# A change to a kernel

A Trainium2 kernel in raw Bass. Each change is traced through the code before it is run; then its result is given, and at the end why.

## The inputs

From the reference program:

~~~python
kernel_name = 'mk_flamingo_gated_d2_seqx_r4_c89df9'
~~~

The reference program's inputs, by name, type and shape:

~~~text
x: float32 [8, 112, 512]
ctx_512: float32 [8, 375, 128]
g_xattn: float32 [2]
g_ffn: float32 [2]
L0_xattn_Wq: float32 [2048, 512]
L0_xattn_w_kc_q: float32 [16, 128, 384]
L0_xattn_w_kc_kv: float32 [16, 128, 128]
L0_xattn_W_qr: float32 [16, 384, 64]
L0_xattn_W_kr: float32 [16, 128, 64]
L0_xattn_Wo: float32 [512, 2048]
L0_ffn_w1: float32 [2048, 512]
L0_ffn_b1: float32 [2048]
L0_ffn_w2: float32 [512, 2048]
L0_ffn_b2: float32 [512]
L1_xattn_Wq: float32 [2048, 512]
L1_xattn_w_kc_q: float32 [16, 128, 384]
L1_xattn_w_kc_kv: float32 [16, 128, 128]
L1_xattn_W_qr: float32 [16, 384, 64]
L1_xattn_W_kr: float32 [16, 128, 64]
L1_xattn_Wo: float32 [512, 2048]
L1_ffn_W0: float32 [2048, 512]
L1_ffn_bias0: float32 [2048]
L1_ffn_W1: float32 [512, 2048]
L1_ffn_bias1: float32 [512]
~~~

## The kernel

This version passes the check below. Parts that the changes do not touch are left out, as marked.

~~~python
from contextlib import ExitStack
import concourse.bass as bass
from concourse import mybir
ALU = mybir.AluOpType
ACT = mybir.ActivationFunctionType
AX_X = mybir.AxisListType.X
F32 = mybir.dt.float32
F16 = mybir.dt.float16
BF16 = mybir.dt.bfloat16
ds = bass.ds
P = 128
B, S, D = 8, 112, 512
L, DC = 375, 128
H, K, DCQ, R = 16, 128, 384, 64
F = 2048
T = B * S
NT = T // P
HALF = T // 2
LC, LP = 3, L // 3
LPAD = L + 1
DK = D // P
QK = DCQ // P
FK = F // P
PAIRS = H // 2
ABS_W = 512
N_ABS = 2 * D * F // (P * ABS_W)
WC = 4
W_SCALE = 64.0
M_SCALE = 1024.0
P_SCALE = 2.0 ** 14
KV_SCALE = 64.0
MAGIC = 1.5 * 2.0 ** 23
EPS = 1e-5
TURN, SCORES, EXPS, NORM = ("T",), ("X",), ("E",), ("N",)
# ... lines 35 to 48 stand in the diff
    [TURN, SCORES, ("S", 2), ("K", 4), ("W", 0)],
    [TURN, SCORES, ("S", 3), ("K", 5), ("M", 0)],
    [TURN, SCORES, ("S", 4), ("K", 6), ("F", 0)],
    [TURN, SCORES, ("S", 5), ("K", 7), ("R", 0), ("Q", 0)],
    [TURN, SCORES, ("S", 6), ("K", 0), ("U", 1)],
# ... lines 54 to 67 stand in the diff
    [TURN, ("S", 2), EXPS, ("K", 4)],
    [TURN, ("S", 3), EXPS, ("K", 5), ("M", 0)],
    [TURN, ("S", 4), EXPS, ("K", 6)],
    [TURN, ("S", 5), EXPS, ("K", 7), ("R", 0), ("Q", 0)],
    [TURN, ("S", 6), EXPS, ("K", 0), ("U", 1)],
# ... lines 73 to 86 stand in the diff
    [SCORES, TURN, ("S", 2), NORM, ("W", 0)],
    [SCORES, TURN, ("S", 3), NORM, ("M", 0)],
    [SCORES, TURN, ("S", 4), NORM],
    [SCORES, TURN, ("S", 5), NORM, ("R", 0), ("Q", 0)],
    [SCORES, TURN, ("S", 6), NORM, ("U", 1)],
    [SCORES, TURN, ("S", 7), NORM],
])
GPSIMD = ([
    [NORM, ("K", 2)],
    [*ropes(2, 2, 1), NORM, ("K", 3)],
    [*ropes(3, 2, 1), NORM, ("K", 4)],
    [NORM, ("K", 5)],
    [NORM, ("K", 6)],
    [*ropes(0, 2, 1), NORM, ("K", 7)],
    [*ropes(1, 2, 1), NORM, ("K", 0)],
    [NORM, ("K", 1)],
], [
    [NORM, ("K", 2)], [NORM, ("K", 3)], [NORM, ("K", 4)], [NORM, ("K", 5)],
    [NORM, ("K", 6)], [NORM, ("K", 7)], [NORM, ("K", 0)], [NORM, ("K", 1)],
])
MARKS = ("X", "T", "E", "N", "H", "L", "V")
SPLIT_KINDS = ("A", "C", "U", "M", "Q", "R")
def flamingo(nc, x_d, out_d, w, tab):
    with ExitStack() as ctx:
# ... lines 111 to 114 left out
        kvT = sb("kvT", [P, 2, B * L], F16)
# ... lines 116 to 134 left out
        def view(region, at, shape, dt):
# ... lines 136 to 139 left out
            v = region[:, at:at + words]
# ... lines 141 to 146 left out
            return v, at + words
        ctx_hi, a = view(arena, 0, [H, T], F16)
        ctx_lo, a = view(arena, a, [H, T], F16)
        u_hi, a = view(arena, a, [H, D], F16)
        u_lo, a = view(arena, a, [H, D], F16)
# ... lines 152 to 162 left out
        wqr, a = view(scratch, a, [QK, 2 * R], F32)
        wkr_hi, a = view(scratch, a, [2 * R], F16)
        wkr_lo, a = view(scratch, a, [2 * R], F16)
        w_sb, a = view(scratch, a, [2 * R], F32)
# ... lines 167 to 176 left out
        prob, a = view(scratch, a, [2, 2, L], F32)
# ... lines 178 to 210 left out
        def load_pair(sp, layer, q, free=None, names=()):
            order = ("qr", "kcq", "wq") if layer == 1 or free is not None else ("wq", "kcq", "qr")
            for n in names or order + ("kckv", "wo"):
                src = w[f"{n}{layer}"][ds(q, 1)]
                if free is not None:
                    free(n)
                if n == "qr":
                    for h in range(2):
                        sp.dma_start(raw_qr[h * R:(h + 1) * R, :],
                                     src[:, :, h, :].rearrange("a p n -> (a p) n"))\
                            .then_inc(raw_sems[layer][n], 16)
                    continue
                dst = {"wq": raw_wq, "kcq": raw_kcq if layer == 0 else raw_kcq[:, 0:2 * DCQ],
# ... lines 224 to 228 left out
                sp.dma_start(dst, src).then_inc(raw_sems[layer][n], 16)
# ... lines 230 to 254 left out
        def norm_apply(dve, m, t, x):
# ... lines 256 to 258 left out
            nc.vector.tensor_scalar(xn_sb[:, t % 2, :], x[:, t, :], n_mv[:, t, 0:1],
                                    n_rstd[:, t:t + 1], ALU.subtract,
# ... lines 261 to 274 left out
        def norm_low(dve, m, t, bank):
            dve.wait_ge(m.high, t + 1)
            nc.vector.tensor_tensor(xnT[:, 1, :, t * P:(t + 1) * P],
                                    ps[:, bank, :].rearrange("p (c n) -> p c n", c=DK),
                                    xnT[:, 0, :, t * P:(t + 1) * P],
                                    ALU.subtract).then_inc(m.low, 1)
# ... lines 281 to 295 left out
        def start_scalar(act):
# ... lines 297 to 302 left out
            act.dma_start(ropeq[0:R, 5, :], tab["ropeq"][R:P, 5, :]).then_inc(s_ropeq, 16)
            act.dma_start(ropeq[R:P, 5, :], tab["ropeq"][0:R, 5, :]).then_inc(s_ropeq, 16)
# ... lines 305 to 360 left out
        def kv_halves(act, b):
            act.wait_ge(kv_turned, b + 1)
            nc.scalar.activation(kvT[:, 0, b * L:(b + 1) * L], ps[:, 6 + b % 2, 0:L],
                                 ACT.Copy).then_inc(kv_high, 1)
        def kvn_high(act, b):
            act.wait_ge(kv_roped, b // 2 + 1)
            nc.scalar.activation(kvn_hi[0:LP, b:b + 2], kvn[0:LP, b:b + 2], ACT.Copy,
                                 scale=KV_SCALE).then_inc(kvn_halved, 1)
        def kvn_low(dve, b):
            dve.wait_ge(kvn_halved, b // 2 + 1)
            nc.vector.scalar_tensor_tensor(
                kvn_lo[0:LP, b:b + 2].rearrange("p b c d -> p (b c d)"),
                kvn[0:LP, b:b + 2].rearrange("p b c d -> p (b c d)"), KV_SCALE,
                kvn_hi[0:LP, b:b + 2].rearrange("p b c d -> p (b c d)"),
                ALU.mult, ALU.subtract).then_inc(kvn_split, 1)
        def kv_lows(dve, b):
            dve.wait_ge(kv_high, b + 1)
            nc.vector.tensor_tensor(kvT[:, 1, b * L:(b + 1) * L], ps[:, 6 + b % 2, 0:L],
                                    kvT[:, 0, b * L:(b + 1) * L],
                                    ALU.subtract).then_inc(kv_low, 1)
        asum = stat[:, 216:248]
        w_absed = sem("ternary_weights_abs")
        abs_loaded = [sem(f"ternary_part_loaded{i}") for i in range(2)]
        def attention(layer):
            groups = [g for slot in TENSOR[layer] for g in slot if g[0] not in MARKS]
            order = [g for g in groups if g[0] not in ("S", "K", "F")]
            groups = [g for g in groups if g[0] != "Q"]
            NG = len(order)
            at = {g: i for i, g in enumerate(order)}
            bank_of = {g: 2 + i % 4 for i, g in enumerate(groups)}
            bank_of.update({("Q", n): bank_of["F", n] for n in range(2) if layer == 1})
            N_THIS = at["C" if layer == 0 else "Q", 1] + 1
            this = order[:N_THIS]
            last_u = max((("U", 0), ("U", 1)), key=lambda g: (g in this, at[g]))
            split_order = [g for g in order if g[0] in SPLIT_KINDS]
            NS = len(split_order)
            split_at = {g: i for i, g in enumerate(split_order)}
            tag = f"l{layer}"
            raw = raw_sems[layer]
            split_hi = sem(f"{tag}_weights_high")
            split_lo = sem(f"{tag}_weights_low")
            group_done = sem(f"{tag}_group_done")
            group_high = sem(f"{tag}_group_high")
            group_out = sem(f"{tag}_group_out")
            rope_add = sem(f"{tag}_rope_sums") if layer == 0 else None
            swapped = sem(f"{tag}_rope_swapped") if layer == 0 else None
            last_add = sem(f"{tag}_rope_last_sums") if layer == 0 else None
            k_done = sem(f"{tag}_k_done")
            k_out = sem(f"{tag}_k_out")
            taken = sem(f"{tag}_taken")
            padded = sem(f"{tag}_padded")
            k_high = sem(f"{tag}_k_high")
            k_ready = sem(f"{tag}_k_ready")
            scores_done = sem(f"{tag}_scores_done")
            max_done = sem(f"{tag}_max_done")
            exp_done = sem(f"{tag}_exp_done")
            recip_done = sem(f"{tag}_recip_done")
            prob_done = sem(f"{tag}_prob_done")
            turn_done = sem(f"{tag}_transposed")
            turn_high = sem(f"{tag}_transposed_high")
            turn_out = sem(f"{tag}_transposed_out")
            sum_done = sem(f"{tag}_weighted_sum")
            sum_high = sem(f"{tag}_sum_high")
            sum_out = sem(f"{tag}_sum_out")
            def nth(q, per, k):
                return q * per + k + 1
            def nth_group(q, g):
                return nth(q, NG, at[g]) + (NG if g in this else 0)
            def nth_split(q, g):
                return nth(q, NS, split_at[g]) + (NS if g in this else 0)
            def batch(p, s, back):
                return (p, s - back) if s >= back else (p - 1, s - back + B)
            def is_batch(p):
                return not isinstance(p, int) or 0 <= p < PAIRS
            def first(p):
                return isinstance(p, int) and p < 0
            kv_behind = {5: (0, 1), 6: (2, 3, 4), 7: (5, 6, 7)}
            def runs(p, g):
                if g[0] == "S":
                    return is_batch(batch(p, g[1], 3)[0])
                return is_batch(pair_of(p, g))
            def pair_of(p, g):
                return p if g in this or (g[0] == "K" and g[1] >= 2) else p + 1
            def bank(p, g):
                return ps[:, bank_of[g], :]
            def sums_ps(s):
                return bank(0, ("S", s))[:, 0:2 * S].rearrange("p (h n) -> p h n", h=2)
            def wait_bank(eng, p, g):
                here = [x for x in groups if bank_of[x] == bank_of[g]]
                i = here.index(g) - 1
                while True:
                    it = p if i >= 0 else p - 1
                    if isinstance(it, int) and it < -1:
                        return
                    if runs(it, here[i]):
                        break
                    i -= 1
                last = here[i]
                if last[0] == "S":
                    pair, s = batch(it, last[1], 3)
                    eng.wait_ge(sum_out, nth(pair, B, s))
                elif last[0] == "K":
                    eng.wait_ge(k_out, nth(pair_of(it, last), B, last[1]))
                elif last[0] == "F":
                    eng.wait_ge(group_out, nth_group(pair_of(it, last), ("Q", last[1])))
                else:
                    eng.wait_ge(group_out, nth_group(pair_of(it, last), last))
# ... lines 468 to 470 left out
            c_scale = 1.0 if layer == 0 else 1.0 / M_SCALE
            def pieces(p, g):
                kind, n = g[0], g[1]
                src = bank(p, g)
                if kind == "A":
                    return src[:, 0:HALF], qhk_hi[:, n % 2, :], qhk_lo[:, n % 2, :], 1.0 / W_SCALE
                if kind in ("C", "Q"):
# ... lines 478 to 480 left out
                if kind == "R":
                    return src[:, 0:2 * R], wkr_hi, wkr_lo, W_SCALE
                return src, mq_hi, mq_lo, M_SCALE
            with nc.Block() as block:
                @block.sync
                def _(sp):
                    if layer == 0:
                        start_sync(sp)
                    def swap(p, u):
                        g = ("B", u, 2)
                        if not runs(p, g):
                            return
                        q = pair_of(p, g)
                        sp.wait_ge(group_out, nth_group(q, g))
                        sp.dma_start(turned[0:R, 2, :], unswapped[R:P]).then_inc(swapped, 16)
                        sp.dma_start(turned[R:P, 2, :], unswapped[0:R]).then_inc(swapped, 16)
                    def weights(q, *names):
                        def free(n):
                            if n == "qr":
                                sp.wait_ge(group_done, nth_group(q - 1, ("R", 0)))
                            elif n in ("kckv", "wo"):
                                sp.wait_ge(group_done, nth_group(q - 1, last_u))
                            elif layer == 0:
                                sp.wait_ge(split_lo, nth(q - 1, 2, 0 if n == "wq" else 1))
                            else:
                                sp.wait_ge(group_done,
                                           nth_group(q - 1, ("M" if n == "wq" else "W", 0)))
                        load_pair(sp, layer, q, free, names)
# ... lines 509 to 520 left out
                    if layer == 0:
# ... lines 522 to 530 left out
                def _(pe):
                    def scores(p, s):
                        pe.wait_ge(group_out, nth_group(p, ("C" if layer == 0 else "Q",
# ... lines 534 to 538 left out
                        for i, (a, b) in enumerate(((qr_hi, kr_hi), (qr_hi, kr_lo), (qr_lo, kr_hi))):
                            for hh in range(2):
                                rows = slice(hh * R, (hh + 1) * R)
                                last = nc.tensor.matmul(scores_ps[:, hh, 0:L], a[rows, s, :],
                                                        b[rows, s % 2, 0:L],
                                                        start=(i == 0), stop=(i == 2))
                        last.then_inc(scores_done, 1)
                    def keys(p, g):
                        q, b = pair_of(p, g), g[1]
                        wait_bank(pe, p, g)
                        pe.wait_ge(group_out, nth_group(q, ("R", 0)))
                        if layer == 0 and first(p):
                            pe.wait_ge(kv_low, b + 1)
                        for i, (v, j) in enumerate(((wkr_hi, 0), (wkr_hi, 1), (wkr_lo, 0))):
                            last = nc.tensor.matmul(bank(p, g)[:, 0:L], v,
                                                    kvT[:, j, b * L:(b + 1) * L],
# ... lines 555 to 565 left out
                    def weigh(it, slot):
                        p, s = batch(it, slot, 3)
                        pe.wait_ge(turn_out, nth(p, B, s) + 1)
                        if layer == 0 and isinstance(p, int) and p == 0:
# ... lines 570 to 575 left out
                                last = nc.tensor.matmul(bank(it, ("S", slot))[:, 0:2 * S],
                                                        kv[0:LP, s, c, :],
                                                        pr[0:LP, s % 2, cols],
                                                        start=(c == 0 and i == 0),
                                                        stop=(c == LC - 1 and i == 2))
# ... lines 581 to 591 left out
                    def group(p, g):
# ... lines 593 to 603 left out
                        if layer == 0 and first(p) and g == ("A", 0):
                            pe.wait_ge(n0.low, (HALF + P - 1) // P)
                        if kind == "A":
# ... lines 607 to 612 left out
                        if kind in ("F", "Q"):
                            pe.wait_ge(group_out, nth_group(q, ("M", 0)))
# ... lines 615 to 622 left out
                        if kind == "B":
                            pe.wait_ge(group_out, nth_group(q, ("A", n)))
# ... lines 625 to 631 left out
                        if kind == "C":
                            pe.wait_ge(rope_add, nth(q, 4, 2 * n + 1))
                            pe.wait_ge(last_add, nth(q, 4, 2 * n + 1))
                            pe.wait_ge(group_out, nth_group(q, ("G", 0)))
                            for c in range(QK):
                                for h in range(2):
                                    cols = slice(h * R, (h + 1) * R)
# ... lines 639 to 641 left out
                        if kind == "G":
# ... lines 643 to 646 left out
                        if kind == "R":
                            pe.wait_ge(raw["qr"], nth(q, 1, 0) * 32)
                            last = nc.tensor.transpose(out[:, 0:2 * R], raw_qr[:, DCQ:DCQ + DC],
                                                       eye)
                        if kind == "U":
                            pe.wait_ge(raw["kckv"], nth(q, 1, 0) * 16)
                            pe.wait_ge(raw["wo"], nth(q, 1, 0) * 16)
                            last = nc.tensor.matmul(out, raw_kckv[:, hh, :], raw_wo[:, hh, :],
                                                    start=True, stop=True)
                        if kind == "W":
                            pe.wait_ge(raw["kcq"], nth(q, 1, 0) * 16)
                            pe.wait_ge(group_out, nth_group(q, ("G", 0)))
                            for h in range(2):
                                cols = slice(h * R, (h + 1) * R)
                                for c in range(QK):
                                    at_k = (h * QK + c) * K
                                    last = nc.tensor.matmul(out[:, cols],
                                                            raw_kcq[:, at_k:at_k + K],
                                                            wqr[:, c, cols],
                                                            start=(c == 0), stop=(c == QK - 1))
                        if kind == "M":
                            pe.wait_ge(raw["wq"], nth(q, 1, 0) * 16)
                            pe.wait_ge(group_out, nth_group(q, ("W", 0)))
                            for c in range(DK):
                                for h in range(2):
                                    at_q = h * D + c * P
                                    last = nc.tensor.matmul(
                                        out[:, (2 * c + h) * R:(2 * c + h + 1) * R],
                                        raw_wq[:, at_q:at_q + P], w_sb[:, h * R:(h + 1) * R],
                                        start=True, stop=True)
                        last.then_inc(group_done, 1)
                    def iteration(p, slots=range(B)):
                        for s in slots:
                            for g in TENSOR[layer][s]:
                                if g[0] == "X":
                                    if is_batch(p):
                                        scores(p, s)
                                elif g[0] == "T":
                                    if is_batch(batch(p, s, 2)[0]):
                                        turn(*batch(p, s, 2))
                                elif g[0] not in MARKS and runs(p, g):
                                    group(p, g)
                            if layer == 0 and first(p):
                                for b in kv_behind.get(s, ()):
                                    kv_turn(pe, b)
                    if layer == 0:
                        start_tensor(pe)
                    pe.sem_inc(group_done, N_THIS)
                    pe.sem_inc(turn_done, 2)
                    pe.sem_inc(sum_done, 2)
                    iteration(-1)
                    pe.wait_ge(group_out, NG)
                    if layer == 0:
                        pe.wait_ge(kv_low, B)
                    iteration(0)
                    with pe.Fori(1, PAIRS - 1) as p:
                        iteration(p)
                    iteration(PAIRS - 1)
                    iteration(PAIRS, range(3))
                @block.scalar
                def _(act):
                    def exps(p, s):
                        act.wait_ge(max_done, nth(p, B, s))
                        act.wait_ge(turn_done, nth(p, B, s))
                        for hh in range(2):
                            last = nc.scalar.activation(
                                prob[0:S, s % 2, hh, :], scores_ps[0:S, hh, 0:L], ACT.Exp,
                                bias=mxn[0:S, s % 2, hh:hh + 1],
                                accum_out=rsum[0:S, s % 2, hh:hh + 1])
                        last.then_inc(exp_done, 1)
                    def turned_out(p, s):
                        act.wait_ge(turn_done, nth(p, B, s) + 2)
                        act.wait_ge(sum_done, nth(p, B, s))
                        nc.scalar.activation(
                            probT_hi[0:LP, s % 2, :].rearrange("p (c n) -> p c n", c=LC),
                            turn_ps[0:LP, :, 0:2 * S], ACT.Copy).then_inc(turn_high, 1)
                    def sums_high(p, s, slot):
                        act.wait_ge(sum_done, nth(p, B, s) + 2)
                        nc.scalar.activation(ctx_hi[:, ds(2 * p, 2), s * S:(s + 1) * S],
                                             sums_ps(slot), ACT.Copy,
                                             scale=1.0 / (P_SCALE * KV_SCALE)).then_inc(sum_high, 1)
                    def keys_out(p, g):
                        q, b = pair_of(p, g), g[1]
                        act.wait_ge(k_done, nth(q, B, b))
                        if not (first(p) or (isinstance(q, int) and q == 0 and b < 2)):
                            act.wait_ge(k_ready, nth(q, B, b - 2))
                        nc.scalar.activation(kr[:, b % 2, 0:L], bank(p, g)[:, 0:L], ACT.Copy,
                                             scale=1.0 / W_SCALE).then_inc(k_out, 1)
                    def group_hi(p, g):
                        if g[0] == "S":
                            sums_high(*batch(p, g[1], 3), g[1])
                        if g[0] == "K":
                            keys_out(p, g)
                        if g[0] not in SPLIT_KINDS:
                            return
                        q = pair_of(p, g)
                        act.wait_ge(group_done, nth_group(q, g))
                        if g[0] == "U":
                            nc.scalar.activation(u_hi[:, ds(2 * q + g[1], 1), :],
                                                 bank(p, g)[:, None, :], ACT.Copy,
                                                 scale=W_SCALE).then_inc(group_high, 1)
                        else:
                            src, hi, _, scale = pieces(p, g)
                            nc.scalar.activation(hi, src, ACT.Copy, scale=scale)\
                                .then_inc(group_high, 1)
                    def weights_high(q, n):
                        name = ("wq", "kcq")[n]
                        act.wait_ge(raw[name], nth(q, 1, 0) * 16)
                        if not (isinstance(q, int) and q == 0):
                            act.wait_ge(group_done, nth_group(q - 1, (("A", 3), ("B", 3, 1))[n]))
                        if n == 0:
                            dst, src = wq_hi.rearrange("p c n -> p (c n)"), raw_wq
                        else:
                            dst = kcq_hi
                            src = raw_kcq.rearrange("p (h n) -> p h n", h=2)[:, :, 0:DCQ]
                        nc.scalar.activation(dst, src, ACT.Copy,
                                             scale=W_SCALE).then_inc(split_hi, 1)
                    def iteration(p, slots=range(B)):
                        for s in slots:
                            for g in SCALAR[layer][s]:
                                if g[0] == "T":
                                    if is_batch(batch(p, s, 2)[0]):
                                        turned_out(*batch(p, s, 2))
                                elif g[0] == "E":
                                    if is_batch(p):
                                        exps(p, s)
                                elif g[0] == "H":
                                    if is_batch(p + 1):
                                        weights_high(p + 1, g[1])
                                elif g[0] == "V":
                                    if is_batch(p):
                                        absolute(p, g[1])
                                elif g[0] not in MARKS and runs(p, g):
                                    group_hi(p, g)
                            if layer == 0 and first(p):
                                for b in kv_behind.get(s, ()):
                                    kv_halves(act, b)
                                    if b % 2:
                                        kvn_high(act, b - 1)
                    def load_abs(p, i):
                        act.dma_start(wabs[:, i % 2:i % 2 + 1, :],
                                      w["w12"][ds(p, 1), :, i * ABS_W:(i + 1) * ABS_W]
                                      .rearrange("a p n -> p a n")).then_inc(abs_loaded[i % 2], 16)
                    def absolute(p, i):
                        if not (isinstance(p, int) and p == PAIRS - 1 and i == 3):
                            if not (isinstance(p, int) and p == 0 and i == 0):
                                act.wait_ge(w_absed, 4 * p + i)
                            load_abs(*((p, i + 1) if i < 3 else (p + 1, 0)))
                        act.wait_ge(abs_loaded[i % 2], 32 * p + 16 * (i // 2) + 16)
                        nc.scalar.activation(wabs[:, i % 2, :], wabs[:, i % 2, :], ACT.Abs,
                                             accum_out=asum[:, ds(4 * p + i, 1)])\
                            .then_inc(w_absed, 1)
                    if layer == 0:
                        start_scalar(act)
                        load_abs(0, 0)
                    else:
                        act.preload_act_table(ACT.Exp)
                    act.sem_inc(exp_done, 1)
                    act.sem_inc(group_high, sum(g in split_order for g in this))
                    iteration(-1)
                    iteration(0)
                    with act.Fori(1, PAIRS - 1) as p:
                        iteration(p)
                    iteration(PAIRS - 1)
                    iteration(PAIRS, range(3))
                @block.vector
                def _(dve):
                    def maxima(p, s):
                        dve.wait_ge(scores_done, nth(p, B, s))
                        nc.vector.tensor_reduce(mxn[0:S, s % 2, :], scores_ps[0:S, :, 0:L],
                                                AX_X, ALU.max, negate=True).then_inc(max_done, 1)
                    def reciprocals(p, s):
                        dve.wait_ge(exp_done, nth(p, B, s) + 1)
                        nc.vector.reciprocal(rinv[0:S, s % 2, :],
                                             rsum[0:S, s % 2, :]).then_inc(recip_done, 1)
                    def sums_low(p, s, slot):
                        dve.wait_ge(sum_high, nth(p, B, s))
                        nc.vector.scalar_tensor_tensor(
                            ctx_lo[:, ds(2 * p, 2), s * S:(s + 1) * S], sums_ps(slot),
                            1.0 / (P_SCALE * KV_SCALE),
                            ctx_hi[:, ds(2 * p, 2), s * S:(s + 1) * S],
                            ALU.mult, ALU.subtract).then_inc(sum_out, 1)
                    def rope(p, q, g):
                        _, u, j = g
                        src = bank(p, g)[:, 0:HALF].rearrange("p (b n) -> p b n", b=B // 2)
                        for dst, t in (((roped[:, u % 2, 0], 0), (turned[:, 1], 4)),
                                       ((roped[:, u % 2, 1], 1), (turned[:, 0], 3)),
                                       ((roped[:, u % 2, 2], 2), (unswapped, 5)))[j]:
                            last = nc.vector.tensor_tensor(
                                dst.rearrange("p (b n) -> p b n", b=B // 2), src,
                                ropeq[:, t:t + 1, :].to_broadcast([P, B // 2, S]), ALU.mult)
                        return last
                    def group_lo(p, g):
                        kind, n = g[0], g[1]
                        if kind == "S":
                            sums_low(*batch(p, n, 3), n)
                            return
                        if kind == "K":
                            return
                        q = pair_of(p, g)
                        if kind in SPLIT_KINDS:
                            dve.wait_ge(group_high, nth_split(q, g))
                            if kind == "U":
                                h = ds(2 * q + n, 1)
                                nc.vector.scalar_tensor_tensor(
                                    u_lo[:, h, :], bank(p, g)[:, None, :], W_SCALE, u_hi[:, h, :],
                                    ALU.mult, ALU.subtract).then_inc(group_out, 1)
                            else:
                                src, hi, lo, scale = pieces(p, g)
                                nc.vector.scalar_tensor_tensor(
                                    lo, src, scale, hi, ALU.mult,
                                    ALU.subtract).then_inc(group_out, 1)
                            return
                        dve.wait_ge(group_done, nth_group(q, g))
                        if kind == "G":
                            nc.vector.tensor_copy(wqr.rearrange("p c n -> p (c n)"),
                                                  bank(p, g)[:, 0:DCQ]).then_inc(group_out, 1)
                        if kind == "W":
                            nc.vector.tensor_copy(w_sb, bank(p, g)[:, 0:2 * R])\
                                .then_inc(group_out, 1)
                        if kind == "B":
                            if g[2] == 0 and not (first(p) and n == 0):
                                dve.wait_ge(rope_add, nth(q, 4, n - 1))
                            if g[2] == 2 and not (first(p) and n == 0):
                                dve.wait_ge(last_add, nth(q, 4, n - 1))
                            rope(p, q, g).then_inc(group_out, 1)
                    def turned_low(p, s):
                        dve.wait_ge(turn_high, nth(p, B, s))
                        nc.vector.tensor_tensor(
                            probT_lo[0:LP, s % 2, :].rearrange("p (c n) -> p c n", c=LC),
                            turn_ps[0:LP, :, 0:2 * S],
                            probT_hi[0:LP, s % 2, :].rearrange("p (c n) -> p c n", c=LC),
                            ALU.subtract).then_inc(turn_out, 1)
                    def weights_low(q, n):
                        dve.wait_ge(split_hi, nth(q, 2, n))
                        hi, lo, src = ((wq_hi, wq_lo, raw_wq.rearrange("p (c n) -> p c n", c=DK)),
                                       (kcq_hi, kcq_lo, raw_kcq.rearrange(
                                           "p (h n) -> p h n", h=2)[:, :, 0:DCQ]))[n]
                        nc.vector.scalar_tensor_tensor(lo, src, W_SCALE, hi, ALU.mult,
                                                       ALU.subtract).then_inc(split_lo, 1)
                    def iteration(p, slots=range(B)):
                        for s in slots:
                            for g in VECTOR[layer][s]:
                                if g[0] == "X":
                                    if is_batch(p):
                                        maxima(p, s)
                                elif g[0] == "T":
                                    if is_batch(batch(p, s, 2)[0]):
                                        turned_low(*batch(p, s, 2))
                                    if layer == 0 and isinstance(p, int) and p == 0 and s < B // 2:
                                        kvn_low(dve, 2 * s)
                                elif g[0] == "N":
                                    if is_batch(p):
                                        reciprocals(p, s)
                                elif g[0] == "L":
                                    if is_batch(p + 1):
                                        weights_low(p + 1, g[1])
                                elif g[0] not in MARKS and runs(p, g):
                                    group_lo(p, g)
                            if layer == 0 and first(p):
                                for b in kv_behind.get(s, ()):
                                    kv_lows(dve, b)
                    if layer == 0:
                        start_vector(dve)
                    dve.sem_inc(turn_out, 1)
                    dve.sem_inc(group_out, N_THIS)
                    iteration(-1)
                    iteration(0)
                    with dve.Fori(1, PAIRS - 1) as p:
                        iteration(p)
                    iteration(PAIRS - 1)
                    iteration(PAIRS, range(3))
                @block.gpsimd
                def _(pool):
                    def add(q, u, second):
                        if second:
                            pool.wait_ge(swapped, nth(q, 4, u) * 32)
                        else:
                            pool.wait_ge(group_out, nth_group(q, ("B", u, 1)))
                        rows = slice(2, 3) if second else slice(0, 2)
                        nc.gpsimd.tensor_tensor(roped[:, u % 2, rows], roped[:, u % 2, rows],
                                                turned[:, rows], ALU.add)\
                            .then_inc(last_add if second else rope_add, 1)
                    def keys_split(q, b):
                        pool.wait_ge(k_out, nth(q, B, b))
                        pool.sem_inc(taken, 1)
                        nc.gpsimd.tensor_copy(kr_hi[:, b % 2, 0:L], kr[:, b % 2, 0:L])\
                            .then_inc(k_high, 1)
                        pool.wait_ge(k_high, nth(q, B, b))
                        nc.gpsimd.tensor_tensor(kr_lo[:, b % 2, 0:L], kr[:, b % 2, 0:L],
                                                kr_hi[:, b % 2, 0:L],
                                                ALU.subtract).then_inc(k_ready, 1)
                    def normalise(p, s):
                        pool.wait_ge(recip_done, nth(p, B, s))
                        pool.sem_inc(taken, 1)
# ... lines 942 to 946 left out
                    def iteration(p, slots=range(B)):
                        for s in slots:
                            for g in GPSIMD[layer][s]:
# ... lines 950 to 952 left out
                                elif g[0] == "B" and runs(p, g):
                                    add(pair_of(p, g), g[1], g[2] == 2)
                                elif g[0] == "K" and runs(p, g):
                                    keys_split(pair_of(p, g), g[1])
                    if layer == 0:
# ... lines 958 to 1005 left out
        def f0_scale_rows(link, lo, hi):
# ... lines 1007 to 1011 left out
            link(nc.vector.tensor_tensor(r, r, part(0), ALU.subtract))
            link(nc.vector.tensor_copy(part(1), r))
            link(nc.vector.tensor_tensor(r, r, part(1), ALU.subtract))
# ... lines 1015 to 1017 left out
        def f0_quantise(link, t, xq):
            link(nc.vector.tensor_scalar(xc[:, t, :], xc[:, t, :], gs[:, t:t + 1], MAGIC, ALU.mult,
                                         ALU.add))
            nc.vector.tensor_scalar(xq, xc[:, t, :], MAGIC, 127.0, ALU.subtract,
# ... lines 1022 to 1025 left out
        def middle():
# ... lines 1027 to 1065 left out
            h_late, a = view(arena, 2 * H * T // 2, [3, F], F32)
            squares_late, a = view(arena, a, [F], F32)
            assert a == 22528
            hq, a = view(arena, H * T // 2, [2, F], BF16)
            hqT, a = view(arena, a, [2, FK, P], BF16)
            xq_late, a = view(arena, a, [NT - N_EARLY, D], BF16)
            assert a <= 2 * H * T // 2
# ... lines 1073 to 1086 left out
            with nc.Block() as block:
# ... lines 1088 to 1101 left out
                def _(pool):
# ... lines 1103 to 1116 left out
                    for i in range(3):
                        if i > 0:
                            nc.gpsimd.tensor_tensor(b1_raw, b1_raw, b1_parts[:, i - 1, :],
                                                    ALU.subtract).then_inc(b1_chain, 1)
# ... lines 1121 to 1142 left out
                def _(dve):
# ... lines 1144 to 1148 left out
                    def add(t):
# ... lines 1150 to 1158 left out
                        nc.vector.tensor_scalar(xc[:, t, :], x_sb[:, t, :], f0_mv[:, t, 0:1],
                                                None, ALU.subtract).then_inc(x_centred, 1)
# ... lines 1161 to 1163 left out
                    def ternary(n):
# ... lines 1165 to 1171 left out
                        nc.vector.scalar_tensor_tensor(wtern[g][:, c, :], wraw[:, n % 2, :],
                                                       nthr[:, g:g + 1], junk[:, 0, :], ALU.is_lt,
                                                       ALU.subtract).then_inc(wused, 1)
# ... lines 1175 to 1200 left out
                    def rounded(t):
# ... lines 1202 to 1204 left out
                        nc.vector.tensor_scalar(hq[:, t % 2, :], h_sb(t), MAGIC, MAGIC,
                                                ALU.add, ALU.subtract).then_inc(hq_done, 1)
# ... lines 1207 to 1217 left out
                    dve.sem_inc(summed, 1)
# ... lines 1219 to 1273 left out
                def _(pe):
                    def project(t):
                        if t >= 2:
                            pe.wait_ge(added, t - 1)
                        for h in range(H):
                            for i, (a, c) in enumerate(((ctx_hi, u_hi), (ctx_hi, u_lo),
                                                        (ctx_lo, u_hi))):
                                last = nc.tensor.matmul(ps[:, 5 + t % 2, :],
                                                        a[:, h, t * P:(t + 1) * P],
                                                        c[:, h, :], start=(h == 0 and i == 0),
                                                        stop=(h == H - 1 and i == 2))
                        last.then_inc(done, 1)
                    def turn_x(t):
# ... lines 1287 to 1290 left out
                        at = 4 * 1024
                        for c in range(DK):
                            nc.tensor.transpose(psb[:, at + c * P:at + (c + 1) * P],
                                                xq(t)[:, c * P:(c + 1) * P], identb[:, :])
                        nc.tensor.transpose(psb[0:6, at + D:at + D + P], f0_rows[:, t, :],
# ... lines 1296 to 1312 left out
                    def turn_h(t):
# ... lines 1314 to 1316 left out
                        for c in range(FK):
                            at = 5 * 1024 + c * P
                            last = nc.tensor.transpose(psb[:, at:at + P],
# ... lines 1320 to 1380 left out
                def _(act):
                    def xqT_out(t):
                        act.wait_ge(xqT_ps, t + 1)
                        at = 4 * 1024
                        nc.scalar.activation(rowT(t), psb[0:6, at + D:at + D + P], ACT.Copy)
                        nc.scalar.activation(xqT(t), psb[:, at:at + D]
# ... lines 1387 to 1455 left out
        def out_projection():
# ... lines 1457 to 1463 left out
            with nc.Block() as block:
# ... lines 1465 to 1472 left out
                def _(pe):
                    def tile(t, b):
                        for h in range(H):
                            for i, (a, c) in enumerate(((ctx_hi, u_hi), (ctx_hi, u_lo),
                                                        (ctx_lo, u_hi))):
                                last = nc.tensor.matmul(ps[:, b, :], a[:, h, ds(t * P, P)],
                                                        c[:, h, :], start=(h == 0 and i == 0),
                                                        stop=(h == H - 1 and i == 2))
# ... lines 1481 to 1493 left out
                def _(dve):
# ... lines 1495 to 1503 left out
                    def low_half(c):
                        dve.wait_ge(high, c + 1)
                        nc.vector.scalar_tensor_tensor(wsplit_lo[:, c, :], wraw[:, c % 2, :],
                                                       W_SCALE, wsplit_hi[:, c, :], ALU.mult,
                                                       ALU.subtract).then_inc(wused, 1)
# ... lines 1509 to 1523 left out
        def ffn1():
# ... lines 1525 to 1539 left out
            with nc.Block() as block:
# ... lines 1541 to 1584 left out
                def _(act):
                    act.preload_act_table(ACT.Gelu)
                    act.wait_ge(s_bias0, 16)
                    act.sem_inc(gelu_done, 4)
# ... lines 1589 to 1606 left out
                def _(dve):
                    dve.sem_inc(rounded, 2)
                    for c in range(WC):
                        dve.wait_ge(high, c + 1)
                        nc.vector.scalar_tensor_tensor(w1_lo[:, c, :], wraw[:, c % 2, :], W_SCALE,
                                                       w1_hi[:, c, :], ALU.mult,
                                                       ALU.subtract).then_inc(w_used, 1)
# ... lines 1614 to 1630 left out
def kernel(**inputs):
# ... lines 1632 to 1639 left out
    order = np.concatenate([q[0:128], q[192:320], q[128:192], q[320:384]])
    swapped = np.concatenate([order[0:256], order[256:384], order[320:384], order[256:320]])
    for n in range(2):
        wq, kcq = i[f"L{n}_xattn_Wq"], i[f"L{n}_xattn_w_kc_q"]
        wqr, wkr = i[f"L{n}_xattn_W_qr"], i[f"L{n}_xattn_W_kr"]
        kckv, wo = i[f"L{n}_xattn_w_kc_kv"], i[f"L{n}_xattn_Wo"]
        if n == 0:
# ... lines 1647 to 1650 left out
            wqr = wqr[:, order, :]
# ... lines 1652 to 1656 left out
        a = np.concatenate([wqr, wkr], axis=1).reshape(PAIRS, 2, DCQ + DC, R)
# ... lines 1658 to 1676 left out
    cq, sq = cos_q.T[order].reshape(QK, P, S), sin_q.T[order].reshape(QK, P, S)
    const = {"ropeq": con((np.concatenate([cq, sq]) / np.float32(W_SCALE)).transpose(1, 0, 2))}
    cos_k, sin_k = table(L, DC)
# ... lines 1680 to 1693 left out
~~~

## The check

Each version is built for the chip and then run in the instruction-level simulator with its race detector on. The run must end, and the outputs must be finite and agree with the reference within bounds. A version can fail by a data race, a semaphore race, a deadlock, NaN or inf, wrong values, a read of memory that it has not written, or a refusal by the build. The simulator fills memory that was never written with NaN and refuses most reads of bytes that still belong to an earlier tile. The race detector takes semaphore waits and drains, with what follows from them, as order. Queue order serves between TensorE's matmuls and transposes, except in the row-tile case below; on another engine it does not order a compute instruction's write after an earlier compute instruction's read, whatever the distance. It also counts as data races, when nothing orders them, two engines on one PSUM bank and 32-partition quadrant, reads included; two matmuls from different row tiles of one tiling mode into one bank and quadrant; and two Pool instructions in which different Q7 cores both read or both write the same 16 partitions, the cores being counted from each operand's start partition. A wait on an engine's compute instruction covers its earlier compute instructions. Most reads of SBUF or PSUM bytes last written under another tensor's name are refused, padding included.

## Change 1, to the kernel above

~~~diff
--- before.py
+++ after.py
@@ -35,14 +35,14 @@
 def ropes(u, *blocks):
     return [("B", u, j) for j in blocks]
 TENSOR = ([
-    [TURN, SCORES, ("A", 2), ("S", 0), ("K", 2), *ropes(2, 2, 0)],
-    [TURN, SCORES, *ropes(2, 1), ("A", 3), ("S", 1), ("K", 3), *ropes(3, 2)],
+    [TURN, SCORES, *ropes(2, 2, 0), ("S", 0), ("K", 2), ("A", 3)],
+    [TURN, SCORES, *ropes(2, 1), ("S", 1), ("K", 3), *ropes(3, 2)],
     [TURN, SCORES, *ropes(3, 0, 1), ("S", 2), ("K", 4), ("U", 0)],
-    [TURN, SCORES, ("S", 3), ("C", 1), ("K", 5)],
-    [TURN, SCORES, ("A", 0), ("G", 0), ("S", 4), ("K", 6), *ropes(0, 2, 0)],
-    [TURN, SCORES, *ropes(0, 1), ("A", 1), ("S", 5), ("K", 7), ("R", 0), *ropes(1, 2)],
+    [TURN, SCORES, ("S", 3), ("A", 0), ("C", 1), ("K", 5)],
+    [TURN, SCORES, *ropes(0, 2, 0), ("G", 0), ("S", 4), ("K", 6), ("A", 1)],
+    [TURN, SCORES, *ropes(0, 1), ("S", 5), ("K", 7), ("R", 0), *ropes(1, 2)],
     [TURN, SCORES, *ropes(1, 0, 1), ("S", 6), ("K", 0), ("U", 1)],
-    [TURN, SCORES, ("S", 7), ("C", 0), ("K", 1)],
+    [TURN, SCORES, ("S", 7), ("A", 2), ("C", 0), ("K", 1)],
 ], [
     [TURN, SCORES, ("S", 0), ("K", 2), ("Q", 1)],
     [TURN, SCORES, ("S", 1), ("K", 3), ("G", 0), ("U", 0)],
@@ -54,14 +54,14 @@
     [TURN, SCORES, ("S", 7), ("K", 1), ("F", 1)],
 ])
 SCALAR = ([
-    [TURN, EXPS, ("A", 2), ("S", 0), ("K", 2), ("V", 0)],
-    [TURN, EXPS, ("A", 3), ("S", 1), ("K", 3), ("V", 1)],
-    [TURN, ("S", 2), EXPS, ("K", 4), ("U", 0), ("H", 0)],
-    [TURN, ("S", 3), EXPS, ("H", 1), ("C", 1), ("K", 5)],
-    [TURN, EXPS, ("A", 0), ("S", 4), ("K", 6), ("V", 2)],
-    [TURN, EXPS, ("A", 1), ("S", 5), ("K", 7), ("R", 0), ("V", 3)],
+    [TURN, EXPS, ("S", 0), ("K", 2), ("A", 3), ("V", 0)],
+    [TURN, EXPS, ("S", 1), ("K", 3), ("H", 0), ("V", 1)],
+    [TURN, ("S", 2), EXPS, ("K", 4), ("U", 0)],
+    [TURN, ("S", 3), EXPS, ("H", 1), ("A", 0), ("C", 1), ("K", 5)],
+    [TURN, EXPS, ("S", 4), ("K", 6), ("A", 1), ("V", 2)],
+    [TURN, EXPS, ("S", 5), ("K", 7), ("R", 0), ("V", 3)],
     [TURN, ("S", 6), EXPS, ("K", 0), ("U", 1)],
-    [TURN, ("S", 7), EXPS, ("C", 0), ("K", 1)],
+    [TURN, ("S", 7), EXPS, ("A", 2), ("C", 0), ("K", 1)],
 ], [
     [TURN, ("S", 0), EXPS, ("K", 2), ("Q", 1)],
     [TURN, ("S", 1), EXPS, ("K", 3), ("U", 0)],
@@ -73,14 +73,14 @@
     [TURN, ("S", 7), EXPS, ("K", 1)],
 ])
 VECTOR = ([
-    [SCORES, TURN, NORM, ("A", 2), ("S", 0), *ropes(2, 2, 0)],
-    [SCORES, TURN, *ropes(2, 1), NORM, ("A", 3), ("S", 1), *ropes(3, 2)],
+    [SCORES, TURN, NORM, *ropes(2, 2, 0), ("S", 0), ("A", 3)],
+    [SCORES, TURN, *ropes(2, 1), NORM, ("S", 1), ("L", 0), *ropes(3, 2)],
     [SCORES, TURN, *ropes(3, 0, 1), ("S", 2), NORM, ("U", 0)],
-    [SCORES, TURN, ("S", 3), NORM, ("L", 0), ("C", 1)],
-    [("L", 1), SCORES, TURN, NORM, ("A", 0), ("G", 0), ("S", 4), *ropes(0, 2, 0)],
-    [SCORES, TURN, *ropes(0, 1), NORM, ("A", 1), ("S", 5), ("R", 0), *ropes(1, 2)],
+    [SCORES, TURN, ("S", 3), NORM, ("A", 0), ("L", 1), ("C", 1)],
+    [SCORES, TURN, NORM, *ropes(0, 2, 0), ("G", 0), ("S", 4), ("A", 1)],
+    [SCORES, TURN, *ropes(0, 1), NORM, ("S", 5), ("R", 0), *ropes(1, 2)],
     [SCORES, TURN, *ropes(1, 0, 1), ("S", 6), NORM, ("U", 1)],
-    [SCORES, TURN, ("S", 7), NORM, ("C", 0)],
+    [SCORES, TURN, ("S", 7), NORM, ("A", 2), ("C", 0)],
 ], [
     [SCORES, TURN, ("S", 0), NORM, ("Q", 1)],
     [SCORES, TURN, ("S", 1), NORM, ("G", 0), ("U", 0)],
~~~

### Trace

1. The hunks, in diff order.
 - `TENSOR[0]`: ("A", 2) leaves slot 0 for slot 7. ("A", 3) goes from slot 1 to the end of slot 0. ("A", 0) goes from slot 4 to slot 3, ahead of ("C", 1). ("A", 1) goes from slot 5 to the end of slot 4. `*ropes(0, 2, 0)` moves to the head of slot 4, and in slot 0 `*ropes(2, 2, 0)` now precedes ("S", 0).
 - `SCALAR[0]`: the same A moves, with ("H", 0) brought from slot 2 to slot 1 (`wq_hi`, `split_hi`).
 - `VECTOR[0]`: the same A moves, with ("L", 0) in slot 1 and ("L", 1) in slot 3 (`wq_lo`, `kcq_lo`, `split_lo`).
 - `SYNC` and `GPSIMD` programs are untouched, and so is all code in `attention`.

2. `order` for layer 0 drops S, K and F. `ropes(u, *blocks)` yields ("B", u, j). The new order with its indices is: B(2,2) 0, B(2,0) 1, A3 2, B(2,1) 3, B(3,2) 4, B(3,0) 5, B(3,1) 6, U0 7, A0 8, C1 9, B(0,2) 10, B(0,0) 11, G 12, A1 13, B(0,1) 14, R 15, B(1,2) 16, B(1,0) 17, B(1,1) 18, U1 19, A2 20, C0 21. So NG = 22.

3. `N_THIS = at["C" if layer == 0 else "Q", 1] + 1` gives 9 + 1 = 10, and `this = order[:N_THIS]` takes indices 0 to 9. Before the change the order began A2, B(2,2), B(2,0), B(2,1), A3, B(3,2), B(3,0), B(3,1), U0, C1, so `N_THIS` was also 10, but its members differed: A2 was in and A0 was out. Now A0 is in and A2 is out. The count being equal hides a swap of membership.

4. What does membership do? `pair_of` returns `p if g in this or (...) else p + 1`. Hence in iteration p, A0 now serves pair p, A2 serves pair p + 1, A3 serves p, and A1 serves p + 1. The rope groups keep theirs: B(0,*) at indices 10, 11 and 14 serve p + 1; B(2,*) serve p. For A2 this is consistent: it is computed in slot 7 of iteration p for p + 1, and B(2,*) of iteration p + 1 use it. For A0, is the product for pair p + 1 made before B(0,*) of pair p + 1? A0 in slot 3 of iteration p makes pair p, while B(0,2) in slot 4 of the same iteration wants pair p + 1.

5. Run the first trip, iteration(-1), on TensorE. Except for S, `runs(p, g)` is `is_batch(pair_of(p, g))`, with `is_batch` needing 0 <= p < PAIRS.
 - Slots 0 to 2: B(2,*), A3, B(3,*), U0 have pair -1 and are skipped. S and K2 to K4 are skipped too.
 - Slot 3: A0 has pair -1 and is skipped; C1 and K5 likewise.
 - Slot 4: B(0,2) has pair 0, so `group(-1, ("B", 0, 2))` is issued.
 The start-up line `if layer == 0 and first(p) and g == ("A", 0): pe.wait_ge(n0.low, ...)` is therefore never reached, though its presence shows that A0 is expected to run in that prologue.

6. Does the bank wait stop or release B(0,2)? With S and K counted, B(0,2) is index 18 of 38 in `groups`, bank 2 + 18 % 4 = 4. Earlier groups in that bank are indices 14 (S3), 10 (B(3,1)), 6 (S1), 2 (S0). None runs at -1: `batch(-1, 3, 3)` is (-1, 0) and the others give -1 or -2. The loop then reaches it = -2 and returns. No wait is emitted there.

7. Next comes `if kind == "B": pe.wait_ge(group_out, nth_group(q, ("A", n)))`, with q = 0 and n = 0. `nth_group` is `nth(q, NG, at[g]) + (NG if g in this else 0)`: 0 * 22 + 8 + 1 + 22 = 31. Before the change A0 had index 10 and was outside `this`, so the value was 11, met by A0 itself in slot 4 of the same trip. Now TensorE waits for `group_out` >= 31.

8. Can `group_out` reach 31 without TensorE? It begins with `dve.sem_inc(group_out, N_THIS)`, which is 10. In iteration(-1) VectorE's A0 is skipped, and its first running group is B(0,2), which waits `dve.wait_ge(group_done, nth_group(q, g))` = 10 + 1 = 11. `group_done` begins at 10 through `pe.sem_inc(group_done, N_THIS)`, and its next increment is `last.then_inc(group_done, 1)` of TensorE's B(0,2) group itself. Every printed increment of `group_out` is on VectorE behind that wait. So `group_out` stays at 10, `group_done` at 10, and both engines are stuck.

9. Could the whole prologue supply 31 in some other manner? Even if every group of iteration(-1) completed, 12 groups are outside `this`, giving 10 + 12 = 22, short of 31. Index 31 belongs to A0 of pair 0, issued in iteration(0), which TensorE reaches only after this wait. The cycle is certain on every schedule.

10. The remaining hunks, briefly. Does ("H", 0) in slot 1 read `raw_wq` too early? `weights_high` waits on `raw["wq"]`, and for q = 0 skips the other wait; in later trips it waits `group_done` for A3 of q - 1. A3 is in `this`, made at the end of slot 0, which precedes slot 1, so that wait is satisfiable. ("L", 0) in slot 1 follows via `split_hi` >= 1, and ("L", 1) in slot 3 via `split_hi` >= 2; ("H", 1) in ScalarE's slot 3 precedes its A0, so these do not block in the first trip. For A0 in later trips, the hi part would wait on a TensorE stream that never arrives there.

11. Could anything fail before the stall? TensorE issues no attention matmul in iteration(-1) before B(0,2). The weight splits of the first trip are ordered by the DMA, `split_hi` and `split_lo`. The new lists only permute tuples whose operands are unchanged in dtype and shape, so no printed build rule is touched. Some helper lines of `group` and the start-up are left out; none of those printed increments `group_out`.

12. Forecast: the fault ranked first is the wait for 31 on `group_out` in slot 4 of iteration(-1), with TensorE and VectorE each waiting for the other. It precedes any wrong pairing of `qhk_hi` data and does not depend on timing. The run is expected to hang.

Verdict before the run: it deadlocks (chance of passing: 2 in 100).

### Result

The version deadlocked.

~~~text
DeadlockException: Deadlock detected!
simulate(): machine quiescent with 30 timeline(s) still parked — deadlock:
  core 0 I-1718: parked on SemWait { wait: SyncWait { sync_type: semaphore, id: 146, ant_name: Some("l0_group_done"), wait_mode: sem_ge_imm, wait_value: Some(14), wait_reg: None }, receive_overhead_ns: 8 }
  core 0 I-219: parked on SemWait { wait: SyncWait { sync_type: semaphore, id: 148, ant_name: Some("l0_group_out"), wait_mode: sem_ge_imm, wait_value: Some(31), wait_reg: None }, receive_overhead_ns: 12 }
  core 0 I-2427: parked on SemWait { wait: SyncWait { sync_type: semaphore, id: 146, ant_name: Some("l0_group_done"), wait_mode: sem_ge_imm, wait_value: Some(11), wait_reg: None }, receive_overhead_ns: 7 }
[cut]
~~~

## Trying a fix

Steps 3 to 8 of the trace found this fault: `l0_group_out` parked at 31 is TensorE's wait on `("A", 0)`, and `l0_group_done` at 11 is VectorE's at `("B", 0, 2)`. The 14 fits ScalarE's A1. A repair must put A0 behind `("C", 1)` in all three lists.

~~~diff
--- before.py
+++ after.py
@@ -39,5 +39,5 @@
     [TURN, SCORES, *ropes(2, 1), ("S", 1), ("K", 3), *ropes(3, 2)],
     [TURN, SCORES, *ropes(3, 0, 1), ("S", 2), ("K", 4), ("U", 0)],
-    [TURN, SCORES, ("S", 3), ("A", 0), ("C", 1), ("K", 5)],
+    [TURN, SCORES, ("S", 3), ("C", 1), ("K", 5), ("A", 0)],
     [TURN, SCORES, *ropes(0, 2, 0), ("G", 0), ("S", 4), ("K", 6), ("A", 1)],
     [TURN, SCORES, *ropes(0, 1), ("S", 5), ("K", 7), ("R", 0), *ropes(1, 2)],
@@ -58,5 +58,5 @@
     [TURN, EXPS, ("S", 1), ("K", 3), ("H", 0), ("V", 1)],
     [TURN, ("S", 2), EXPS, ("K", 4), ("U", 0)],
-    [TURN, ("S", 3), EXPS, ("H", 1), ("A", 0), ("C", 1), ("K", 5)],
+    [TURN, ("S", 3), EXPS, ("H", 1), ("C", 1), ("K", 5), ("A", 0)],
     [TURN, EXPS, ("S", 4), ("K", 6), ("A", 1), ("V", 2)],
     [TURN, EXPS, ("S", 5), ("K", 7), ("R", 0), ("V", 3)],
@@ -77,5 +77,5 @@
     [SCORES, TURN, *ropes(2, 1), NORM, ("S", 1), ("L", 0), *ropes(3, 2)],
     [SCORES, TURN, *ropes(3, 0, 1), ("S", 2), NORM, ("U", 0)],
-    [SCORES, TURN, ("S", 3), NORM, ("A", 0), ("L", 1), ("C", 1)],
+    [SCORES, TURN, ("S", 3), NORM, ("C", 1), ("L", 1), ("A", 0)],
     [SCORES, TURN, NORM, *ropes(0, 2, 0), ("G", 0), ("S", 4), ("A", 1)],
     [SCORES, TURN, *ropes(0, 1), NORM, ("S", 5), ("R", 0), *ropes(1, 2)],
~~~

`N_THIS` becomes 9 and A0 takes index 9 outside `this`, so B(0,2) waits for 10, which A0 in slot 3 of `iteration(-1)` supplies; 9 + 13 gives the 22 awaited before `iteration(0)`. A0 lands in bank 5, which G used in the passing version. The risks are left-out lines: the order of `SYNC` loads against the earlier ("H", 0), and start-up waits for A2 of pair 0. These weigh less than the closed cycle. Chance of passing: 80 in 100.

The patched version passed the check.

The pass confirms that A0 as the tenth group, outside `this`, frees the prologue, and that the left-out start-up and `SYNC` lines, which the forecast guessed at, hold here; it was not run on a chip. The patch cures the fault but gives up A0's place ahead of C1, and on TensorE and ScalarE ahead of K5. "A repair must put A0 behind" is too strong: `this`, the start counts and the increments could change instead. The bank named before the run was wrong: A0 has index 17 in the patched `groups`, so it lands in bank 2 + 17 % 4 = 3, which K5 used in the passing version; bank 5 was its bank in change 1. The three list edits were tested only together.

## Why change 1 failed

The rule comes from the code: a wait must be reachable by increments that do not lie behind it. A group of `order` in `this` is made in the trip of its own pair, one trip later than a group of `order` outside it, so while `this` is `order[:N_THIS]`, one that feeds the next pair's groups in the same trip has to stand after the last member of the prefix. In change 1, B(0,2) of pair 0 ran in `iteration(-1)` and waited for A0 of pair 0, which `this` had put in `iteration(0)`. Before the change C1 closed the prefix and A0 followed it in slot 4. A chip would hang too (not run); the Trainium skill's page on debugging hangs lists unsatisfiable semaphore waits as a cause.

The trace in hindsight. Steps 3 to 8 decided it, and they hold. The trace did not follow ScalarE as far as A1, whose wait for 14 is the first one printed. The result bears out step 6, that no bank wait holds TensorE earlier, and step 11, which rested partly on left-out start-up lines. Step 12's mention of wrong `qhk_hi` pairing was not tested; the patched version makes A0 serve pair p + 1.

To carry over. When groups are reordered in a schedule whose pair is set by a prefix such as `order[:N_THIS]`, recompute the members of the prefix, not only its length, and run the prologue trip for each consumer's wait value.
